# A change to a kernel

A Trainium2 kernel in Tile. Each change is traced through the code before it is run; then its result is given, and at the end why.

## The inputs

From the reference program:

~~~python
kernel_name = 'mk_seq_postln_d2_jaxref_r4_33bc40'
~~~

The reference program's inputs, by name, type and shape:

~~~text
L0_attn_x: float32 [16, 512, 256]
L0_attn_c_attn_w: float32 [768, 256]
L0_attn_c_attn_b: float32 [768]
L0_attn_q2l_w: float32 [32, 16]
L0_attn_q2l_b: float32 [32]
L0_attn_kv2l_w: float32 [32, 16]
L0_attn_kv2l_b: float32 [32]
L0_attn_l2o_w: float32 [16, 32]
L0_attn_l2o_b: float32 [16]
L0_attn_wqk_w: float32 [32, 32]
L0_attn_wqk_b: float32 [32]
L0_attn_cproj_w: float32 [256, 256]
L0_attn_cproj_b: float32 [256]
L0_ffn_w_gate: float32 [704, 256]
L0_ffn_w_up: float32 [704, 256]
L0_ffn_w_down: float32 [256, 704]
L1_attn_norm_w: float32 [256]
L1_attn_a: float32 [16, 64, 64]
L1_attn_b: float32 [16, 16, 64]
L1_attn_c: float32 [16, 64, 16]
L1_attn_skip: float32 [16, 16]
L1_attn_w_out: float32 [256, 256]
L1_attn_b_out: float32 [256]
L1_ffn_W_r: float32 [256, 256]
L1_ffn_W_k: float32 [256, 256]
L1_ffn_W_v: float32 [256, 256]
L1_ffn_mu_r: float32 [256]
L1_ffn_mu_k: float32 [256]
~~~

## The kernel

This version passes the check below. Parts that the changes do not touch are left out, as marked.

~~~python
from contextlib import ExitStack
import numpy as np
import concourse.bass as bass
import concourse.tile as tile
from concourse import mybir
from concourse._compat import with_exitstack
from concourse.masks import make_identity
F32 = mybir.dt.float32
BF16 = mybir.dt.bfloat16
U32 = mybir.dt.uint32
F32R = mybir.dt.float32r
AF = mybir.ActivationFunctionType
ALU = mybir.AluOpType
AX = mybir.AxisListType
PSUM = bass.MemoryType.PSUM
P = 128
B, T, C = 16, 512, 256
NT = T // P
H, HD, L = 16, 16, 32
FF = 704
NFB = 6
LN_EPS = 1e-5
RMS_EPS = 1e-4
QK_SCALE = float(L) ** -0.5
MASKED = -3.0e38
QUARTERS = (((0, 0), (0, 1), (1, 0), (1, 1)), ((0, 0), (1, 0), (0, 1), (1, 1)))
COLS = {}
# ... lines 28 to 31 left out
    COLS[_name] = (sum(n for _, n in COLS.values()), _n)
NCOLS = sum(n for _, n in COLS.values())
def drain(*gens):
    live = [[g, n, 0] for g, n in gens]
    while live:
        live.sort(key=lambda e: e[2] / e[1])
        e = live[0]
        try:
            next(e[0])
            e[2] += 1
        except StopIteration:
            live.remove(e)
@with_exitstack
def tile_kernel(ctx: ExitStack, tc: tile.TileContext, I: dict, out: bass.AP):
    nc = tc.nc
    const = ctx.enter_context(tc.tile_pool(name="const", bufs=1))
    small = ctx.enter_context(tc.tile_pool(name="small", bufs=4))
    ident = const.tile([P, P], F32, name="ident")
    make_identity(nc, ident)
    neg_half = const.tile([P, 4], F32, name="neg_half")
    nc.gpsimd.memset(neg_half, -0.5)
    cols = const.tile([P, NCOLS], F32, name="cols")
    nc.sync.dma_start(cols, I["cols"])
    def col(name, i=0):
        at = COLS[name][0] + i
        return cols[:, at : at + 1]
    xs = tc.dram_tile([B * T, C], F32, name="xs")
    def rstd_of(mv, n, eps):
        ve = small.tile([P, 4], F32, tag="ve", name="ve")
        nc.gpsimd.tensor_scalar(ve[:, :n], mv[:, :n, 1], 1.0, eps, ALU.mult, ALU.add)
        rs = small.tile([P, 4], F32, tag="rstd", name="rstd")
        nc.gpsimd.tensor_tensor(rs[:, :n], ve[:, :n], neg_half[:, :n], ALU.pow)
        return rs
    def stats_into(mv_slice, x):
        st = small.tile([P, 6], F32, tag="bnst", name="bnst")
        nc.vector.bn_stats(st, x)
        nc.vector.bn_aggr(mv_slice, st)
    def layernorm(dst, src):
        mv = small.tile([P, 4, 2], F32, tag="mv", name="mv")
        stats_into(mv[:, 0, :], src)
        rs = rstd_of(mv, 1, LN_EPS)
        nc.vector.tensor_scalar(dst, src, mv[:, 0, 0:1], rs[:, 0:1], ALU.subtract, ALU.mult)
    with ExitStack() as a:
        wts = a.enter_context(tc.tile_pool(name="wts", bufs=1))
        mask = wts.tile([P, T], F32, name="mask")
# ... lines 77 to 81 left out
        cos = wts.tile([P, T], F32, name="cos")
        sin = wts.tile([P, T], F32, name="sin")
        nc.scalar.dma_start(cos, I["cos"])
        nc.scalar.dma_start(sin, I["sin"])
        w1 = wts.tile([P, P], F32, name="w1")
        w2 = wts.tile([P, P], F32, name="w2")
        nc.sync.dma_start(w1, I["bdw"])
        nc.sync.dma_start(w2, I["bdws"])
        nc.vector.tensor_scalar(w1, w1, -QK_SCALE, None, ALU.mult)
        nc.vector.tensor_scalar(w2, w2, QK_SCALE, None, ALU.mult)
        wqkb = wts.tile([P, 1], F32, name="wqkb")
        nc.vector.tensor_scalar(wqkb, col("wqkb"), -QK_SCALE, None, ALU.mult)
        wqk = wts.tile([P, 2, 4, P], F32, name="wqk")
        wv = wts.tile([P, 2, C], F32, name="wv")
        bo = wts.tile([P, C], F32, name="bo")
        cpT = wts.tile([P, 2, C], F32, name="cpT")
        nc.sync.dma_start(cpT, I["cprojT"].rearrange("(n p) c -> p n c", p=P))
        bd = {}
        for k in ("bdq", "bdk", "bdks"):
            bd[k] = wts.tile([P, 256], F32, name=k)
            nc.scalar.dma_start(bd[k], I[k])
        wgT = wts.tile([P, 2, FF], F32, name="wgT")
        wuT = wts.tile([P, 2, FF], F32, name="wuT")
        wdT = wts.tile([P, NFB, C], F32, name="wdT")
        vpad = [wts.tile([P, NT, H, 32], F32, name=f"vpad{i}") for i in range(2)]
        for i in range(2):
            nc.gpsimd.memset(vpad[i], 0.0)
        with ExitStack() as s:
            prep = s.enter_context(tc.tile_pool(name="prep", bufs=1))
            pps = s.enter_context(tc.tile_pool(name="pps", bufs=4, space=PSUM))
            caw = prep.tile([P, 6, C], F32, name="caw")
            nc.sync.dma_start(caw, I["caw"].rearrange("(n p) c -> p n c", p=P))
            bdo = prep.tile([P, 256], F32, name="bdo")
            nc.scalar.dma_start(bdo, I["bdo"])
            rows = prep.tile([1, 512 + C], F32, name="rows")
            nc.sync.dma_start(rows, I["rows"])
            ones = prep.tile([P, P], F32, name="ones")
            nc.gpsimd.memset(ones, 1.0)
            for n in range(4):
                ps = pps.tile([P, 512], F32, tag="pp", name="ps_t")
# ... lines 122 to 125 left out
                nc.any.tensor_copy(
                    wqk[:, :, n, :], ps[:, : 2 * P].rearrange("p (c n) -> p c n", c=2)
                )
            turned = {}
            for k, t in (("k", bd["bdk"]), ("o", bdo)):
                turned[k] = prep.tile([P, 2, P], F32, name=f"turned_{k}")
                ps = pps.tile([P, 512], F32, tag="pp", name="ps_t")
# ... lines 133 to 137 left out
            there = prep.tile([P, P], F32, name="there")
            ps = pps.tile([P, 512], F32, tag="pp", name="ps_g")
# ... lines 140 to 145 left out
            for cc in range(2):
                ps = pps.tile([P, 512], F32, tag="pp", name="ps_w")
# ... lines 148 to 153 left out
            wide = prep.tile([P, 2, P], F32, name="wide")
            for hf in range(2):
                ps = pps.tile([P, 512], F32, tag="pp", name="ps_b")
                nc.tensor.matmul(ps[:, :1], there, col("cab", 4 + hf), start=True, stop=False)
# ... lines 158 to 161 left out
                by = small.tile([P, 1], F32, tag="by", name="by")
                nc.vector.tensor_scalar(by, ps[:, :1], col("l2ob"), None, ALU.add)
                nc.vector.tensor_scalar(wide[:, hf, :], ones, by, None, ALU.mult)
            ps = pps.tile([P, 512], F32, tag="pp", name="ps_bo")
# ... lines 166 to 169 left out
        xin = a.enter_context(tc.tile_pool(name="xin", bufs=2))
        xres = a.enter_context(tc.tile_pool(name="xres", bufs=3))
        att = a.enter_context(tc.tile_pool(name="att", bufs=1))
        stk = a.enter_context(tc.tile_pool(name="stk", bufs=2))
        pp = a.enter_context(tc.tile_pool(name="pp", bufs=6))
        ptp = a.enter_context(tc.tile_pool(name="ptp", bufs=8))
        ffn = a.enter_context(tc.tile_pool(name="ffn", bufs=1))
        ps_s = a.enter_context(tc.tile_pool(name="ps_s", bufs=3, space=PSUM))
        ps_y = a.enter_context(tc.tile_pool(name="ps_y", bufs=1, space=PSUM))
        ps_m = a.enter_context(tc.tile_pool(name="ps_m", bufs=4, space=PSUM))
        def mm(name):
            return ps_m.tile([P, 512], F32, tag="mm", name=name)
        def fp4(dst, x, nb, rows=P):
            n = nb * 16
            sc = ffn.tile([P, 44], F32, tag="q_sc", name="q_sc", bufs=2)[:rows, :nb]
            inv = ffn.tile([P, 44], F32, tag="q_inv", name="q_inv", bufs=2)[:rows, :nb]
            q = ffn.tile([P, FF], F32, tag="q_q", name="q_q", bufs=2)[:rows, :n]
            m = ffn.tile([P, FF], F32, tag="q_m", name="q_m", bufs=2)[:rows, :n]
            def blocks(t):
                return t.rearrange("p (n k) -> p n k", k=16)
            def over(t):
                return t.unsqueeze(2).to_broadcast([rows, nb, 16])
            nc.vector.tensor_reduce(sc, blocks(x), AX.X, ALU.max, apply_absolute_value=True)
            nc.vector.tensor_scalar(sc, sc, 1.0 / 6.0, 1e-12, ALU.mult, ALU.max)
            nc.vector.reciprocal(inv, sc)
            nc.vector.tensor_scalar(inv, inv, 1.0 - 2.0**-23, None, ALU.mult)
            if n > C:
                yield
            nc.vector.tensor_tensor(blocks(q), blocks(x), over(inv), ALU.mult)
            yield
            nc.vector.tensor_scalar(m.bitcast(U32), q.bitcast(U32), 0x7F800000, None, ALU.bitwise_and)
            nc.vector.tensor_scalar(m, m, 1.0, 1.5 * 2.0**22, ALU.max, ALU.mult)
            if n > C:
                yield
            nc.vector.tensor_tensor(q, q, m, ALU.add)
            nc.gpsimd.tensor_tensor(q, q, m, ALU.subtract)
            nc.gpsimd.tensor_tensor(blocks(dst), blocks(q), over(sc), ALU.mult)
        def ffn_weights():
            for name, dst in (("w_gate", wgT), ("w_up", wuT)):
                for r in range(NFB):
                    n = min(P, FF - r * P)
                    w = ffn.tile([P, C], F32, tag="h", name="w", bufs=2)
                    nc.sync.dma_start(w[:n, :], I[name][r * P : r * P + n, :])
                    wq4 = ffn.tile([P, C], F32, tag="hq", name="wq4", bufs=2)
# ... lines 214 to 226 left out
            for r in range(2):
                w = ffn.tile([P, FF], F32, tag="h", name="w", bufs=2)
                nc.sync.dma_start(w, I["w_down"][r * P : r * P + P, :])
                wq4 = ffn.tile([P, FF], F32, tag="hq", name="wq4", bufs=2)
# ... lines 231 to 242 left out
        sum_of = {}
        xT_of, x_of, heads_of, stack_of, y_of = {}, {}, {}, {}, {}
        def load(b):
            xT_of[b] = xin.tile([P, 2, T], F32, tag="xT", name="xT")
            nc.sync.dma_start(xT_of[b], I["xT"][b].rearrange("(n p) t -> p n t", p=P))
        def load_residual(b):
            x = xres.tile([P, NT, C], F32, tag="x", name="x")
            nc.sync.dma_start(x, I["x"][b * T : b * T + T, :].rearrange("(n p) c -> p n c", p=P))
            for j in range(NT):
                nc.gpsimd.tensor_tensor(x[:, j, :], x[:, j, :], bo, ALU.add)
            x_of[b] = x
# ... lines 254 to 268 left out
        def heads(b):
            hs = heads_of[b] = att.tile([P, 4, T], F32, tag="heads", name="heads")
            for n in range(4):
                ps = mm("ps_h")
                for cc in range(2):
                    nc.tensor.matmul(
                        ps, wqk[:, cc, n, :], xT_of[b][:, cc, :], start=cc == 0, stop=cc == 1
                    )
                nc.scalar.activation(hs[:, n, :], ps, AF.Identity, bias=col("cab", n))
                yield 1.7
        def split(x, high, low):
            nc.vector.tensor_scalar(high.bitcast(U32), x.bitcast(U32), 0xFFFFF000, None, ALU.bitwise_and)
            nc.gpsimd.tensor_tensor(low, x, high, ALU.subtract)
        def latents(b, g):
            hs = heads_of[b]
            rs, at = slice(g % 2 * 64, g % 2 * 64 + 64), slice(g % 2 * P, g % 2 * P + P)
            pq = mm("ps_q")
            nc.tensor.matmul(pq, bd["bdq"][rs, at], hs[rs, g // 2, :], start=True, stop=True)
            ct = att.tile([P, T], F32, tag="ct", name="ct")
            st = att.tile([P, T], F32, tag="st", name="st")
            nc.vector.scalar_tensor_tensor(ct, pq, col("q2lb"), cos, ALU.add, ALU.mult)
            nc.vector.scalar_tensor_tensor(st, pq, col("q2lb"), sin, ALU.add, ALU.mult)
            yield 0.65
            pk = mm("ps_k")
            nc.tensor.matmul(pk, bd["bdk"][rs, at], hs[rs, 2 + g // 2, :], start=True, stop=True)
            kc = att.tile([P, T], F32, tag="kc", name="kc")
            nc.vector.scalar_tensor_tensor(kc, pk, col("kv2lb"), cos, ALU.add, ALU.mult)
            pks = mm("ps_ks")
            nc.tensor.matmul(pks, bd["bdks"][rs, at], hs[rs, 2 + g // 2, :], start=True, stop=True)
            ks = att.tile([P, T], F32, tag="ks", name="ks")
            nc.vector.scalar_tensor_tensor(ks, pks, col("kv2lbs"), sin, ALU.add, ALU.mult)
            kr = att.tile([P, T], F32, tag="kr", name="kr")
            kh = att.tile([P, T], F32, tag="kh", name="kh")
            kl = att.tile([P, T], F32, tag="kl", name="kl")
            nc.gpsimd.tensor_tensor(kr, kc, ks, ALU.add)
            split(kr, kh, kl)
            yield 1.2
            pf = mm("ps_qf")
            nc.tensor.matmul(pf, w1, ct, start=True, stop=False)
            nc.tensor.matmul(pf, w2, st, start=False, stop=True)
            qr = att.tile([P, T], F32, tag="qr", name="qr")
            qh = att.tile([P, T], F32, tag="qh", name="qh")
            ql = att.tile([P, T], F32, tag="ql", name="ql")
            nc.scalar.activation(qr, pf, AF.Identity, bias=wqkb)
            split(qr, qh, ql)
            Q = stk.tile([P, 4, T], F32, tag="Q", name="Q")
            K = stk.tile([P, 4, T], F32, tag="K", name="K")
            for h in range(4):
                hr = slice(h * 32, h * 32 + 32)
                for s_, (qq, kk) in enumerate(((qh, kh), (qh, kl), (ql, kh), (ql, kl))):
                    ss = slice(s_ * 32, s_ * 32 + 32)
                    nc.sync.dma_start(K[ss, h, :], kk[hr, :])
                    nc.sync.dma_start(Q[ss, h, :], qq[hr, :])
            stack_of[b, g] = Q, K
            yield 1.8
        def out_projection(b):
            while b not in whole:
                yield None
            x, yT = x_of[b], y_of.pop(b)
            mv = small.tile([P, 4, 2], F32, tag="mv", name="mv")
            for j in range(NT):
                ps = mm("ps_o")
                for hf in range(2):
                    nc.tensor.matmul(
                        ps[:, :C], yT[:, hf, j * P : j * P + P], cpT[:, hf, :],
                        start=hf == 0, stop=hf == 1,
                    )
                nc.vector.tensor_tensor(x[:, j, :], ps[:, :C], x[:, j, :], ALU.add)
                stats_into(mv[:, j, :], x[:, j, :])
                if j < NT - 1:
                    yield 0.45
            rs = rstd_of(mv, 4, LN_EPS)
            for j in range(NT):
                nc.vector.tensor_scalar(
                    x[:, j, :], x[:, j, :], mv[:, j, 0:1], rs[:, j : j + 1],
                    ALU.subtract, ALU.mult,
                )
            yield 0.45
        vector_work = []
        xq_of, hq_of = {}, {}
        def vector_step():
            if vector_work:
                if next(vector_work[0][1], True):
                    vector_work.pop(0)
        def vector_done(key):
            while any(k == key for k, _ in vector_work):
                vector_step()
        def queue(key, gen):
            def steps():
                for _ in gen:
                    yield False
            vector_work.append((key, steps()))
        def quantize(b, j):
            xq_of[b, j] = xq = ffn.tile([P, C], F32, tag="xq", name="xq", bufs=2)
            queue(("x", b, j), fp4(xq, x_of[b][:, j, :], C // 16))
            yield 0.0
        def ffn_up(b, j):
# ... lines 366 to 370 left out
            xqT = ffn.tile([P, 2, P], F32, tag="xqT", name="xqT", bufs=2)
            nc.scalar.copy(xqT.rearrange("p c t -> p (c t)"), ps[:, : 2 * P])
            yield 0.3
            h = ffn.tile([P, FF], F32, tag="h", name="h", bufs=2)
            for f in range(2):
# ... lines 376 to 382 left out
                th = ffn.tile([P, 352], F32, tag="th", name="th", bufs=2)
# ... lines 384 to 386 left out
                if f == 1:
                    hq_of[b, j] = hq = ffn.tile([P, FF], F32, tag="hq", name="hq", bufs=2)
                    queue(("h", b, j), fp4(hq, h, FF // 16))
                yield 2.4
        def ffn_down(b, j):
            vector_done(("h", b, j))
            hq, x = hq_of.pop((b, j)), x_of[b][:, j, :]
            hT = ffn.tile([P, NFB, P], F32, tag="hT", name="hT")
# ... lines 395 to 418 left out
        TILES = [(3, (h,)) for h in range(4)] + [(0, (0, 1, 2, 3))]
        TILES += [(2, (h,)) for h in range(4)] + [(1, (0, 1)), (1, (2, 3))]
        GROUPS = {3: (0, 4), 8: (4, 9), 10: (9, 11)}
        def scores(b, g, k):
            i, hs = TILES[k]
            n = (i + 1) * P
            Q, K = stack_of[b, g]
            S = ps_s.tile([P, T], F32, tag="S", name="S")
            for u, h in enumerate(hs):
                at = u * n
                nc.tensor.matmul(
                    S[:, at : at + n], Q[:, h, i * P : i * P + P].bitcast(F32R),
                    K[:, h, :n].bitcast(F32R), start=True, stop=True,
                )
            w = len(hs)
            nm = small.tile([P, 4], F32, tag="nm", name="nm")
            if g % 2 == 0 and k == 0:
                sum_of[b, g // 2] = small.tile([P, NT, 8], F32, tag="sm", name="sm", bufs=3)
            sm = sum_of[b, g // 2]
            p = pp.tile([P, T], F32, tag="p", name="p")
            for u in range(w):
                at = slice(u * n, u * n + n)
                nc.vector.tensor_tensor_reduce(
                    out=p[:, at], in0=S[:, at], in1=mask[:, T - n :], scale=1.0, scalar=-MASKED,
                    op0=ALU.add, op1=ALU.min, accum_out=nm[:, u : u + 1],
                )
            for u, h in enumerate(hs):
                at = slice(u * n, u * n + n)
                nc.scalar.activation(
                    p[:, at], p[:, at], AF.Exp, bias=nm[:, u : u + 1], scale=-1.0,
                    accum_out=sm[:, i, g % 2 * 4 + h : g % 2 * 4 + h + 1],
                )
            return p
        def turn(k, p):
            i, hs = TILES[k]
            w = len(hs) * (i + 1) * P
            ps = mm("ps_pt")
            for at in range(0, w, P):
                nc.tensor.transpose(ps[:, at : at + P], p[:, at : at + P], ident)
            pT = ptp.tile([P, T], F32, tag="pT", name="pT")
            nc.scalar.copy(pT[:, :w], ps[:, :w])
            return pT
        def weighted(b, g, k0, pTs):
            if g % 2 == 0 and k0 == 0:
                weighted.py = ps_y.tile([P, T], F32, tag="y", name="py")
            py = weighted.py
            if g % 2 == 1 and k0 == 9:
                rc = small.tile([P, NT, 8], F32, tag="rc", name="rc")
                nc.vector.reciprocal(rc, sum_of.pop((b, g // 2)))
                rcx = att.tile([P, NT, 8, 16], F32, tag="rcx", name="rcx")
                nc.gpsimd.tensor_copy(rcx, rc.unsqueeze(3).to_broadcast([P, NT, 8, 16]))
            todo = []
            for k, pT in enumerate(pTs, k0):
                i, hs = TILES[k]
                for u, h in enumerate(hs):
                    for j in range(i + 1):
                        todo.append((i, j, h, pT[:, (u * (i + 1) + j) * P : (u * (i + 1) + j) * P + P]))
            todo.sort(key=lambda e: e[:3])
            for i, j, h, pt in todo:
                r = (g % 2) * 64 + h // 2 * 32
                nc.tensor.matmul(
                    py[r : r + 32, i * P : i * P + P], vpad[b % 2][:, j, g * 4 + h, :], pt,
                    start=j == 0 and h % 2 == 0, stop=j == i and h % 2 == 1, skip_group_check=True,
                )
            if g % 2 == 1 and k0 == 9:
                if g == 1:
                    y_of[b] = att.tile([P, 2, T], F32, tag="yT", name="yT")
                ps = mm("ps_r")
                for i in range(NT):
                    nc.tensor.transpose(
                        ps[:, i * P : i * P + P], rcx[:, i].rearrange("p h d -> p (h d)"), ident
                    )
                rT = att.tile([P, T], F32, tag="rT", name="rT")
                nc.scalar.copy(rT, ps)
                nc.vector.tensor_tensor(y_of[b][:, g // 2, :], py, rT, ALU.mult)
                if g == 3:
                    whole.add(b)
        TASKS = {
# ... lines 497 to 499 left out
        PLAN = [
            "L0.1", "U-2.3", "L0.1", "U-2.3", "L0.1", "D-2.2", *["O-1"] * 4, "Q-1.0", "Q-1.1", "D-2.2",
            "L0.2", "V1", "V1", "L0.2", "V1", "V1", "D-2.3", "U-1.0", "L0.2", "Q-1.2", "U-1.0",
            "L0.3", "D-2.3", "L0.3", "U-1.0", "U-1.1", "Q-1.3", "H1", "H1", "L0.3", "U-1.1", "H1",
# ... lines 504 to 507 left out
        def step(name, args):
            if (name, args) not in tasks:
                tasks[name, args] = TASKS[name](*args)
            return next(tasks[name, args])
        def plan(b):
            todo = []
            for entry in PLAN:
                c, *rest = entry[1:].split(".")
                c = b + int(c)
                if 0 <= c < B:
                    todo.append((entry[0], (c, *map(int, rest))))
                if b == 0 and entry == "U-1.3":
                    todo += [("W", ())] * 30
            return todo
        TIME = {"L": 1.2, "H": 1.7, "V": 0.45, "O": 0.45, "Q": 0.0, "U": 1.7, "D": 1.65, "W": 0.82}
        class Beside:
            def __init__(self, b):
                self.todo = plan(b)
                self.pace = sum(TIME[n] for n, _ in self.todo) / (8 * len(TILES))
                self.left = 0.0
            def half_slot(self):
                vector_step()
                self.left = min(self.left + self.pace, 3.0)
                while self.left > 0 and self.todo:
                    t = step(*self.todo[0])
                    if t is None:
                        return
                    self.left -= t
                    self.todo.pop(0)
            def rest(self):
                while self.todo:
                    if step(*self.todo[0]) is not None:
                        self.todo.pop(0)
        with tc.manual_schedule(engines={mybir.EngineType.PE}):
# ... lines 542 to 545 left out
            slots = [(b, g, k) for b in range(B) for g in range(4) for k in range(len(TILES))]
            ps_of, pts_of = {}, {}
            beside = None
            def finish(n):
                if 0 <= n < len(slots):
                    pts_of[n] = turn(slots[n][2], ps_of.pop(n))
                n -= 1
                if 0 <= n < len(slots):
                    b, g, k = slots[n]
                    if k in GROUPS:
                        k0, k1 = GROUPS[k]
                        weighted(b, g, k0, [pts_of.pop(n - k + q) for q in range(k0, k1)])
            for n, (b, g, k) in enumerate(slots):
                if g == 0 and k == 0:
                    if beside:
                        beside.rest()
                    if b + 1 < B:
                        load(b + 1)
                    if b > 0:
                        load_residual(b)
                    beside = Beside(b)
                ps_of[n] = scores(b, g, k)
                beside.half_slot()
                finish(n - 2)
                beside.half_slot()
            for n in range(len(slots) - 2, len(slots) + 1):
                finish(n)
# ... lines 573 to 575 left out
    wts = ctx.enter_context(tc.tile_pool(name="wts2", bufs=1))
    otp = ctx.enter_context(tc.tile_pool(name="otp", bufs=2))
    histc = ctx.enter_context(tc.tile_pool(name="hist", bufs=2))
    wk2 = ctx.enter_context(tc.tile_pool(name="wk2", bufs=2))
    ps_u = ctx.enter_context(tc.tile_pool(name="ps_u", bufs=3, space=PSUM))
    ps_m = ctx.enter_context(tc.tile_pool(name="ps_m2", bufs=2, space=PSUM))
    def mm2(name):
        return ps_m.tile([P, 512], F32, tag="mm", name=name)
    ta = wts.tile([P, 2, 4, P], F32, name="ta")
    wb = wts.tile([P, 4, 2, 2, P], F32, name="wb")
    nc.gpsimd.memset(wb, 0.0)
    wc = wts.tile([P, 4, 2, 32], F32, name="wc")
    nc.gpsimd.memset(wc, 0.0)
    for par, quarters in enumerate(QUARTERS):
# ... lines 590 to 605 left out
    for k in ("woutT", "wrT", "wkT", "wvT"):
        sq[k] = wts.tile([P, 2, C], F32, name=k)
        nc.sync.dma_start(sq[k], I[k].rearrange("(n p) c -> p n c", p=P))
    bout = wts.tile([P, C], F32, name="bout")
    nc.sync.dma_start(bout, I["bout"].to_broadcast([P, C]))
    nc.vector.tensor_scalar(bout, bout, 0.5, None, ALU.mult)
    carry = wts.tile([P, 2, B], F32, name="carry")
    nc.gpsimd.memset(carry, 0.0)
    TS, RING = 16, 64
    xt = wts.tile([P, 2, RING, B], F32, name="xt")
    def in_ring(g, t0):
        at = (t0 - g * 4) % RING
        cut = min(TS, RING - at)
        return [(0, at, cut)] + ([(cut, 0, TS - cut)] if cut < TS else [])
    def tokens(p):
        return xs[p * 2 * P : p * 2 * P + 2 * P, :].rearrange("(i p) c -> p i c", p=P)
    def normed(p):
        x = wk2.tile([P, 2, C], F32, tag="x", name="x")
        nc.sync.dma_start(x, tokens(p))
        xn = wk2.tile([P, 2, C], F32, tag="xn", name="xn")
        ss = small.tile([P, 2], F32, tag="ss", name="ss")
# ... lines 627 to 632 left out
        rs = small.tile([P, 2], F32, tag="rs", name="rs")
# ... lines 634 to 637 left out
        ps = turned(mm2("ps_xn"), xn)
# ... lines 639 to 645 left out
    def turned(ps, x):
        ps = ps.rearrange("p (c t) -> p c t", c=2)
        for i in range(2):
            for cc in range(2):
                nc.tensor.transpose(
                    ps[:, cc, i * P : i * P + P], x[:, i, cc * P : cc * P + P], ident
                )
        return ps
    def normalized(dst, src, mv):
        rs = rstd_of(mv, 2, LN_EPS)
        for i in range(2):
            nc.vector.tensor_scalar(
                dst[:, i, :], src[:, i, :], mv[:, i, 0:1], rs[:, i : i + 1],
                ALU.subtract, ALU.mult,
            )
    x3_of, mix_of, ka_of, th_of = {}, {}, {}, {}
    def product(dst, left, right, first):
        for c in range(2):
            cs = slice(c * 64, c * 64 + 64)
            nc.tensor.matmul(dst[cs], left[:, cs], right, start=first, stop=not first)
    def out_of_recurrence(p):
        x = wk2.tile([P, 2, C], F32, tag="xm", name="xm")
        nc.sync.dma_start(x, tokens(p))
        nc.gpsimd.tensor_tensor(x, x, bout.unsqueeze(1).to_broadcast([P, 2, C]), ALU.add)
        x3 = x3_of[p] = wk2.tile([P, 2, C], F32, tag="x3", name="x3", bufs=3)
        mv = small.tile([P, 4, 2], F32, tag="mv", name="mv")
        ps, ot = mm2("ps_a"), ot_of.pop(p)
# ... lines 673 to 684 left out
    def mixes(p):
        ps = turned(mm2("ps_x3"), x3_of[p])
        xT = wk2.tile([P, 2, B + 2 * P], F32, tag="x3T", name="x3T")
# ... lines 688 to 690 left out
        d = wk2.tile([P, 2, 2 * P], F32, tag="d", name="d")
        nc.vector.tensor_tensor(d, xT[:, :, B:], xT[:, :, : 2 * P], ALU.subtract)
        for mu in ("muk", "mur"):
            mx = mix_of[p, mu] = wk2.tile([P, 2, 2 * P], F32, tag=mu, name=mu)
# ... lines 695 to 699 left out
    def key(p):
        ps, mx = mm2("ps_k"), mix_of.pop((p, "muk"))
        ka = ka_of[p] = wk2.tile([P, 2, 2 * P], F32, tag="ka", name="ka")
        for dc in range(2):
            own = slice(dc * 2 * P, dc * 2 * P + 2 * P)
            for cc in range(2):
                product(ps[:, own], sq["wkT"][:, cc, dc * P : dc * P + P], mx[:, cc, :], cc == 0)
                if cc == 0:
                    yield 0.43
            nc.vector.tensor_scalar(ka[:, dc, :], ps[:, own], 0.0, None, ALU.max)
            nc.gpsimd.tensor_tensor(ka[:, dc, :], ka[:, dc, :], ka[:, dc, :], ALU.mult)
            yield 0.43
    def gate(p):
        ps, mx = mm2("ps_rr"), mix_of.pop((p, "mur"))
        th = th_of[p] = wk2.tile([P, 2, C], F32, tag="th2", name="th2")
        for i in range(2):
            own = slice(i * C, i * C + C)
            for cc in range(2):
                product(ps[:, own], mx[:, cc, i * P : i * P + P], sq["wrT"][:, cc, :], cc == 0)
                if cc == 0:
                    yield 0.43
            nc.scalar.activation(th[:, i, :], ps[:, own], AF.Tanh, scale=0.5)
            yield 0.43
    def value(p):
        ps, ka, th, x3 = mm2("ps_kv"), ka_of.pop(p), th_of.pop(p), x3_of.pop(p)
        mv = small.tile([P, 4, 2], F32, tag="mv", name="mv")
# ... lines 726 to 740 left out
        o = wk2.tile([P, 2, C], F32, tag="o", name="o")
# ... lines 742 to 746 left out
    hist = [
        [wts.tile([P, 8, 2, 64], F32, name=f"hist{g}{i}") for i in range(2)] for g in range(2)
# ... lines 749 to 767 left out
    def read_out(p):
        ot = ot_of[p] = otp.tile([P, 2, TS * B], F32, tag="ot", name="ot")
# ... lines 770 to 788 left out
        t0, _, u = us[g]
# ... lines 790 to 809 left out
    def beside(M):
        todo = []
        p, old = M - 1, M - 2
        if M == 0:
            todo += [("N", 1)] * 2
        for name, i in (
            ("N", M + 2), *[("K", old)] * 4, *[("G", old)] * 4, ("R", p), ("N", M + 2),
            *[("A", p)] * 4, *[("V", old)] * 2, ("M", p), *[("V", old)] * 2,
        ):
            if 0 <= i < T // TS:
                todo.append((name, i))
        return todo
    TIME = {"N": 0.22, "K": 0.43, "G": 0.43, "R": 1.2, "A": 0.43, "V": 0.43, "M": 0.45}
    KIND = {
# ... lines 824 to 826 left out
    def step(name, i):
        if (name, i) not in tasks:
            tasks[name, i] = KIND[name](i)
        return next(tasks[name, i])
    with tc.manual_schedule(engines={mybir.EngineType.PE}):
        for _ in normed(0):
# ... lines 833 to 843 left out
        pieces.sort(key=lambda e: (e[0] if e[2] else -9, e[1], e[2]))
        making = {}
        def make_inputs(until):
            while pieces and pieces[0][0] <= until:
                _, g, t0, n = pieces.pop(0)
                if (g, t0) not in making:
                    u = ps_u.tile([P, 2, 8, 64], F32, tag="u", name="u")
                    making[g, t0] = (u, inputs(u, g, t0, n))
                next(making[g, t0][1])
        todo, left, pace = [], 0.0, 0.0
        def some(more):
            nonlocal left
            left += more
            while left > 0 and todo:
                left -= step(*todo.pop(0))
        for t in range(T):
            if t % 16 == 0:
# ... lines 861 to 864 left out
                for g in range(2):
                    clean[t // 16, g] = histc.tile([P, 16, 2, 2, B], F32, tag=f"c{g}", name=f"c{g}")
# ... lines 867 to 899 left out
def _layouts(i):
    f = {k: np.asarray(v) for k, v in i.items()}
    def diag(blocks, r, c):
        n = len(blocks)
        d = np.zeros((n * r, n * c), np.float32)
        for k, x in enumerate(blocks):
            d[k * r : k * r + r, k * c : k * c + c] = x
        return d
    def columns(v):
        return v.reshape(-1, P).T
# ... lines 910 to 913 left out
    o = {
# ... lines 915 to 924 left out
        "rows": np.concatenate([np.tile(f["L0_attn_kv2l_b"], H), f["L0_attn_cproj_b"]])[None],
# ... lines 926 to 943 left out
    parts = {
        "cab": columns(f["L0_attn_c_attn_b"]),
        "q2lb": columns(np.tile(f["L0_attn_q2l_b"], 4)),
        "kv2lb": columns(np.tile(f["L0_attn_kv2l_b"], 4)),
        "kv2lbs": columns(np.tile(f["L0_attn_kv2l_b"][swap], 4)),
        "wqkb": columns(np.tile(f["L0_attn_wqk_b"], 4)),
        "l2ob": columns(np.tile(f["L0_attn_l2o_b"], 8)),
# ... lines 951 to 959 left out
    o["cos"] = np.tile(np.repeat(np.cos(ang), 2, axis=0), (4, 1))
    o["sin"] = np.tile(np.repeat(np.sin(ang), 2, axis=0) * np.tile(sign, L // 2)[:, None], (4, 1))
    return {k: np.ascontiguousarray(v, np.float32) for k, v in o.items()}
def kernel(**inputs):
# ... lines 964 to 967 left out
    for name, a in _layouts(inputs).items():
        arrays[f"in_{name}_dram"] = a
        aps[name] = nc.dram_tensor(
            f"in_{name}_dram", a.shape, mybir.dt.from_np(a.dtype), kind="ExternalInput"
        ).ap()
    out = nc.dram_tensor("out_0_dram", (B * T, C), F32, kind="ExternalOutput").ap()
# ... lines 974 to 978 left out
~~~

## The check

Each version is built for the chip and then run in the instruction-level simulator with its race detector on. The run must end, and the outputs must be finite and agree with the reference within bounds. A version can fail by a data race, a semaphore race, a deadlock, NaN or inf, wrong values, a read of memory that it has not written, or a refusal by the build. The simulator fills memory that was never written with NaN and refuses most reads of bytes that still belong to an earlier tile. Tile gives a tile its slot at its first write; tiles of one tag take their slots in the order in which the code first writes them, while other ready work may be reordered; a deadlock over slots is found when the kernel is built.

## Change 1, to the kernel above

~~~diff
--- before.py
+++ after.py
@@ -84,11 +84,8 @@
         nc.scalar.dma_start(cos, I["cos"])
         nc.scalar.dma_start(sin, I["sin"])
         w1 = wts.tile([P, P], F32, name="w1")
-        w2 = wts.tile([P, P], F32, name="w2")
         nc.sync.dma_start(w1, I["bdw"])
-        nc.sync.dma_start(w2, I["bdws"])
         nc.vector.tensor_scalar(w1, w1, -QK_SCALE, None, ALU.mult)
-        nc.vector.tensor_scalar(w2, w2, QK_SCALE, None, ALU.mult)
         wqkb = wts.tile([P, 1], F32, name="wqkb")
         nc.vector.tensor_scalar(wqkb, col("wqkb"), -QK_SCALE, None, ALU.mult)
         wqk = wts.tile([P, 2, 4, P], F32, name="wqk")
@@ -100,6 +97,18 @@
         for k in ("bdq", "bdk", "bdks"):
             bd[k] = wts.tile([P, 256], F32, name=k)
             nc.scalar.dma_start(bd[k], I[k])
+        bd["bdqs"] = wts.tile([P, 256], F32, name="bdqs")
+        q2lbs = wts.tile([P, 1], F32, name="q2lbs")
+        for i in range(2):
+            nc.gpsimd.tensor_copy(bd["bdqs"][:, i::2], bd["bdq"][:, 1 - i :: 2])
+            at = COLS["q2lb"][0]
+            nc.sync.dma_start(q2lbs[i::2, :], I["cols"][1 - i :: 2, at : at + 1])
+        cabk = wts.tile([P, 2], F32, name="cabk")
+        for i in range(2):
+            at = COLS["cab"][0] + 2
+            nc.vector.tensor_copy(
+                cabk[i * 64 : i * 64 + 64, :], cols[64 - i * 64 : 128 - i * 64, at : at + 2]
+            )
         wgT = wts.tile([P, 2, FF], F32, name="wgT")
         wuT = wts.tile([P, 2, FF], F32, name="wuT")
         wdT = wts.tile([P, NFB, C], F32, name="wdT")
@@ -123,9 +132,10 @@
                     nc.tensor.transpose(
                         ps[:, cc * P : cc * P + P], caw[:, n, cc * P : cc * P + P], ident
                     )
-                nc.any.tensor_copy(
-                    wqk[:, :, n, :], ps[:, : 2 * P].rearrange("p (c n) -> p c n", c=2)
-                )
+                to = wqk[:, :, n, :].rearrange("p c (h d) -> p c h d", h=2)
+                of = ps[:, : 2 * P].rearrange("p (c h d) -> p c h d", c=2, h=2)
+                for hf in range(2):
+                    nc.any.tensor_copy(to[:, :, hf, :], of[:, :, 1 - hf if n > 1 else hf, :])
             turned = {}
             for k, t in (("k", bd["bdk"]), ("o", bdo)):
                 turned[k] = prep.tile([P, 2, P], F32, name=f"turned_{k}")
@@ -170,13 +180,11 @@
         xin = a.enter_context(tc.tile_pool(name="xin", bufs=2))
         xres = a.enter_context(tc.tile_pool(name="xres", bufs=3))
         att = a.enter_context(tc.tile_pool(name="att", bufs=1))
-        stk = a.enter_context(tc.tile_pool(name="stk", bufs=2))
-        pp = a.enter_context(tc.tile_pool(name="pp", bufs=6))
-        ptp = a.enter_context(tc.tile_pool(name="ptp", bufs=8))
+        pp = a.enter_context(tc.tile_pool(name="pp", bufs=9))
+        ptp = a.enter_context(tc.tile_pool(name="ptp", bufs=14))
         ffn = a.enter_context(tc.tile_pool(name="ffn", bufs=1))
-        ps_s = a.enter_context(tc.tile_pool(name="ps_s", bufs=3, space=PSUM))
         ps_y = a.enter_context(tc.tile_pool(name="ps_y", bufs=1, space=PSUM))
-        ps_m = a.enter_context(tc.tile_pool(name="ps_m", bufs=4, space=PSUM))
+        ps_m = a.enter_context(tc.tile_pool(name="ps_m", bufs=7, space=PSUM))
         def mm(name):
             return ps_m.tile([P, 512], F32, tag="mm", name=name)
         def fp4(dst, x, nb, rows=P):
@@ -274,53 +282,38 @@
                     nc.tensor.matmul(
                         ps, wqk[:, cc, n, :], xT_of[b][:, cc, :], start=cc == 0, stop=cc == 1
                     )
-                nc.scalar.activation(hs[:, n, :], ps, AF.Identity, bias=col("cab", n))
+                bias = col("cab", n) if n < 2 else cabk[:, n - 2 : n - 1]
+                nc.scalar.activation(hs[:, n, :], ps, AF.Identity, bias=bias)
                 yield 1.7
-        def split(x, high, low):
-            nc.vector.tensor_scalar(high.bitcast(U32), x.bitcast(U32), 0xFFFFF000, None, ALU.bitwise_and)
-            nc.gpsimd.tensor_tensor(low, x, high, ALU.subtract)
         def latents(b, g):
             hs = heads_of[b]
-            rs, at = slice(g % 2 * 64, g % 2 * 64 + 64), slice(g % 2 * P, g % 2 * P + P)
-            pq = mm("ps_q")
-            nc.tensor.matmul(pq, bd["bdq"][rs, at], hs[rs, g // 2, :], start=True, stop=True)
-            ct = att.tile([P, T], F32, tag="ct", name="ct")
-            st = att.tile([P, T], F32, tag="st", name="st")
-            nc.vector.scalar_tensor_tensor(ct, pq, col("q2lb"), cos, ALU.add, ALU.mult)
-            nc.vector.scalar_tensor_tensor(st, pq, col("q2lb"), sin, ALU.add, ALU.mult)
-            yield 0.65
-            pk = mm("ps_k")
-            nc.tensor.matmul(pk, bd["bdk"][rs, at], hs[rs, 2 + g // 2, :], start=True, stop=True)
-            kc = att.tile([P, T], F32, tag="kc", name="kc")
-            nc.vector.scalar_tensor_tensor(kc, pk, col("kv2lb"), cos, ALU.add, ALU.mult)
-            pks = mm("ps_ks")
-            nc.tensor.matmul(pks, bd["bdks"][rs, at], hs[rs, 2 + g // 2, :], start=True, stop=True)
-            ks = att.tile([P, T], F32, tag="ks", name="ks")
-            nc.vector.scalar_tensor_tensor(ks, pks, col("kv2lbs"), sin, ALU.add, ALU.mult)
-            kr = att.tile([P, T], F32, tag="kr", name="kr")
-            kh = att.tile([P, T], F32, tag="kh", name="kh")
-            kl = att.tile([P, T], F32, tag="kl", name="kl")
-            nc.gpsimd.tensor_tensor(kr, kc, ks, ALU.add)
-            split(kr, kh, kl)
-            yield 1.2
-            pf = mm("ps_qf")
-            nc.tensor.matmul(pf, w1, ct, start=True, stop=False)
-            nc.tensor.matmul(pf, w2, st, start=False, stop=True)
-            qr = att.tile([P, T], F32, tag="qr", name="qr")
-            qh = att.tile([P, T], F32, tag="qh", name="qh")
-            ql = att.tile([P, T], F32, tag="ql", name="ql")
-            nc.scalar.activation(qr, pf, AF.Identity, bias=wqkb)
-            split(qr, qh, ql)
-            Q = stk.tile([P, 4, T], F32, tag="Q", name="Q")
-            K = stk.tile([P, 4, T], F32, tag="K", name="K")
-            for h in range(4):
-                hr = slice(h * 32, h * 32 + 32)
-                for s_, (qq, kk) in enumerate(((qh, kh), (qh, kl), (ql, kh), (ql, kl))):
-                    ss = slice(s_ * 32, s_ * 32 + 32)
-                    nc.sync.dma_start(K[ss, h, :], kk[hr, :])
-                    nc.sync.dma_start(Q[ss, h, :], qq[hr, :])
-            stack_of[b, g] = Q, K
-            yield 1.8
+            def pair(turned):
+                for k, part, half in (("q", g // 2, g % 2), ("k", 2 + g // 2, 1 - g % 2)):
+                    rs = slice(half * 64, half * 64 + 64)
+                    ps = mm(f"ps_{k}{turned}")
+                    nc.tensor.matmul(
+                        ps, bd[f"bd{k}{turned}"][rs, half * P : half * P + P], hs[rs, part, :],
+                        start=True, stop=True,
+                    )
+                    yield k, ps
+            of = {}
+            for k, ps in pair(""):
+                of[k] = att.tile([P, T], F32, tag=f"{k}c", name=f"{k}c", bufs=1 if k == "q" else 2)
+                bias = col("q2lb" if k == "q" else "kv2lb")
+                nc.vector.scalar_tensor_tensor(of[k], ps, bias, cos, ALU.add, ALU.mult)
+            yield 0.86
+            for k, ps in pair("s"):
+                x = att.tile([P, T], F32, tag=f"{k}s", name=f"{k}s")
+                bias = q2lbs if k == "q" else col("kv2lbs")
+                nc.vector.scalar_tensor_tensor(x, ps, bias, sin, ALU.add, ALU.mult)
+                nc.gpsimd.tensor_tensor(of[k], of[k], x, ALU.add)
+            yield 0.86
+            ps = mm("ps_qf")
+            nc.tensor.matmul(ps, w1, of["q"], start=True, stop=True)
+            qr = att.tile([P, T], F32, tag="qr", name="qr", bufs=2)
+            nc.scalar.activation(qr, ps, AF.Identity, bias=wqkb)
+            stack_of[b, g] = qr, of["k"]
+            yield 0.86
         def out_projection(b):
             while b not in whole:
                 yield None
@@ -416,91 +409,98 @@
             if j == NT - 1:
                 x_of.pop(b)
             yield 2.6
-        TILES = [(3, (h,)) for h in range(4)] + [(0, (0, 1, 2, 3))]
-        TILES += [(2, (h,)) for h in range(4)] + [(1, (0, 1)), (1, (2, 3))]
-        GROUPS = {3: (0, 4), 8: (4, 9), 10: (9, 11)}
-        def scores(b, g, k):
-            i, hs = TILES[k]
-            n = (i + 1) * P
-            Q, K = stack_of[b, g]
-            S = ps_s.tile([P, T], F32, tag="S", name="S")
-            for u, h in enumerate(hs):
-                at = u * n
-                nc.tensor.matmul(
-                    S[:, at : at + n], Q[:, h, i * P : i * P + P].bitcast(F32R),
-                    K[:, h, :n].bitcast(F32R), start=True, stop=True,
-                )
-            w = len(hs)
-            nm = small.tile([P, 4], F32, tag="nm", name="nm")
-            if g % 2 == 0 and k == 0:
-                sum_of[b, g // 2] = small.tile([P, NT, 8], F32, tag="sm", name="sm", bufs=3)
-            sm = sum_of[b, g // 2]
-            p = pp.tile([P, T], F32, tag="p", name="p")
-            for u in range(w):
-                at = slice(u * n, u * n + n)
-                nc.vector.tensor_tensor_reduce(
-                    out=p[:, at], in0=S[:, at], in1=mask[:, T - n :], scale=1.0, scalar=-MASKED,
-                    op0=ALU.add, op1=ALU.min, accum_out=nm[:, u : u + 1],
-                )
-            for u, h in enumerate(hs):
-                at = slice(u * n, u * n + n)
-                nc.scalar.activation(
-                    p[:, at], p[:, at], AF.Exp, bias=nm[:, u : u + 1], scale=-1.0,
-                    accum_out=sm[:, i, g % 2 * 4 + h : g % 2 * 4 + h + 1],
-                )
-            return p
-        def turn(k, p):
-            i, hs = TILES[k]
-            w = len(hs) * (i + 1) * P
+        BLOCKS = (((3, 0),), ((2, 0),), ((1, 0), (0, 2 * P)))
+        PLACE = ((0, 0), (1, 0), (1, 1), (0, 1))
+        def scores(b, g, n):
+            q, k = stack_of[b, g]
+            S = [mm("S") for _ in range(4)]
+            for i, at in BLOCKS[n]:
+                w = (i + 1) * P
+                for h in range(4):
+                    rs = slice(h * 32, h * 32 + 32)
+                    nc.tensor.matmul(
+                        S[h][:, at : at + w], q[rs, i * P : i * P + P], k[rs, :w],
+                        start=True, stop=True,
+                    )
+            if n == 0:
+                sum_of[b, g] = small.tile([P, 2, 2, 4], F32, tag="sm", name="sm", bufs=3)
+            ps = [pp.tile([P, T], F32, tag="p", name="p") for _ in range(4)]
+            for h in range(4):
+                for i, at in BLOCKS[n]:
+                    own = slice(at, at + (i + 1) * P)
+                    nm = small.tile([P, 1], F32, tag="nm", name="nm", bufs=12)
+                    half, cb = PLACE[i]
+                    nc.vector.tensor_tensor_reduce(
+                        out=ps[h][:, own], in0=S[h][:, own], in1=mask[:, T - (i + 1) * P :],
+                        scale=1.0, scalar=-MASKED, op0=ALU.add, op1=ALU.min, accum_out=nm,
+                    )
+                    nc.scalar.activation(
+                        ps[h][:, own], ps[h][:, own], AF.Exp, bias=nm, scale=-1.0,
+                        accum_out=sum_of[b, g][:, cb, half, h : h + 1],
+                    )
+            return ps
+        def turn(n, p):
+            w = sum(i + 1 for i, _ in BLOCKS[n]) * P
             ps = mm("ps_pt")
             for at in range(0, w, P):
                 nc.tensor.transpose(ps[:, at : at + P], p[:, at : at + P], ident)
             pT = ptp.tile([P, T], F32, tag="pT", name="pT")
             nc.scalar.copy(pT[:, :w], ps[:, :w])
             return pT
-        def weighted(b, g, k0, pTs):
-            if g % 2 == 0 and k0 == 0:
-                weighted.py = ps_y.tile([P, T], F32, tag="y", name="py")
-            py = weighted.py
-            if g % 2 == 1 and k0 == 9:
-                rc = small.tile([P, NT, 8], F32, tag="rc", name="rc")
-                nc.vector.reciprocal(rc, sum_of.pop((b, g // 2)))
-                rcx = att.tile([P, NT, 8, 16], F32, tag="rcx", name="rcx")
-                nc.gpsimd.tensor_copy(rcx, rc.unsqueeze(3).to_broadcast([P, NT, 8, 16]))
-            todo = []
-            for k, pT in enumerate(pTs, k0):
-                i, hs = TILES[k]
-                for u, h in enumerate(hs):
-                    for j in range(i + 1):
-                        todo.append((i, j, h, pT[:, (u * (i + 1) + j) * P : (u * (i + 1) + j) * P + P]))
-            todo.sort(key=lambda e: e[:3])
-            for i, j, h, pt in todo:
-                r = (g % 2) * 64 + h // 2 * 32
-                nc.tensor.matmul(
-                    py[r : r + 32, i * P : i * P + P], vpad[b % 2][:, j, g * 4 + h, :], pt,
-                    start=j == 0 and h % 2 == 0, stop=j == i and h % 2 == 1, skip_group_check=True,
-                )
-            if g % 2 == 1 and k0 == 9:
-                if g == 1:
+        undivided = []
+        def weighted(b, g, pTs):
+            if g % 2 == 0:
+                weighted.py = ps_y.tile([P, 2, 2, P], F32, tag="y", name="py")
+            py = weighted.py[:, g % 2]
+            rc = small.tile([P, 16], F32, tag="rc", name="rc")
+            nc.vector.reciprocal(rc, sum_of.pop((b, g)).rearrange("p c e h -> p (c e h)"))
+            rcx = att.tile([P, 2, P], F32, tag="rcx", name="rcx")
+            nc.gpsimd.tensor_copy(
+                rcx.rearrange("p c (n d) -> p (c n) d", d=16),
+                rc.unsqueeze(2).to_broadcast([P, 16, 16]),
+            )
+            quarters = [[], [], [], []]
+            for n, blocks in enumerate(BLOCKS):
+                for i, at in blocks:
+                    for h in range(4):
+                        for j in range(i + 1):
+                            pt = pTs[n * 4 + h][:, at + j * P : at + j * P + P]
+                            quarters[PLACE[i][0] * 2 + h // 2].append((i, j, h, pt))
+            for q in quarters:
+                q.sort(key=lambda e: e[:3])
+            for four in zip(*quarters):
+                for q, (i, j, h, pt) in enumerate(four):
+                    nc.tensor.matmul(
+                        py[q * 32 : q * 32 + 32, PLACE[i][1], :], vpad[b % 2][:, j, g * 4 + h, :], pt,
+                        start=j == 0 and h % 2 == 0, stop=j == i and h % 2 == 1,
+                        skip_group_check=True,
+                    )
+            undivided.append((b, g, py, rcx))
+        def divide():
+            for b, g, py, rcx in undivided:
+                if g == 0:
                     y_of[b] = att.tile([P, 2, T], F32, tag="yT", name="yT")
                 ps = mm("ps_r")
-                for i in range(NT):
-                    nc.tensor.transpose(
-                        ps[:, i * P : i * P + P], rcx[:, i].rearrange("p h d -> p (h d)"), ident
-                    )
-                rT = att.tile([P, T], F32, tag="rT", name="rT")
-                nc.scalar.copy(rT, ps)
-                nc.vector.tensor_tensor(y_of[b][:, g // 2, :], py, rT, ALU.mult)
+                for cb in range(2):
+                    nc.tensor.transpose(ps[:, cb * P : cb * P + P], rcx[:, cb, :], ident)
+                rT = att.tile([P, 2, P], F32, tag="rT", name="rT")
+                nc.scalar.copy(rT.rearrange("p c t -> p (c t)"), ps[:, : 2 * P])
+                to = y_of[b][g % 2 * 64 : g % 2 * 64 + 64, g // 2, :]
+                to = to.rearrange("p (i t) -> p i t", t=P)
+                for half, blocks in enumerate((slice(0, 4, 3), slice(1, 3))):
+                    hs = slice(half * 64, half * 64 + 64)
+                    nc.vector.tensor_tensor(to[:, blocks, :], py[hs], rT[hs], ALU.mult)
                 if g == 3:
                     whole.add(b)
+            undivided.clear()
         TASKS = {
             "L": latents, "H": heads, "V": values, "O": out_projection, "Q": quantize,
             "U": ffn_up, "D": ffn_down, "W": ffn_weights,
         }
         PLAN = [
-            "L0.1", "U-2.3", "L0.1", "U-2.3", "L0.1", "D-2.2", *["O-1"] * 4, "Q-1.0", "Q-1.1", "D-2.2",
+            "L0.1", "U-2.3", "L0.1", "U-2.3", "D-2.2", "L0.1", *["O-1"] * 4, "Q-1.0", "Q-1.1", "D-2.2",
             "L0.2", "V1", "V1", "L0.2", "V1", "V1", "D-2.3", "U-1.0", "L0.2", "Q-1.2", "U-1.0",
-            "L0.3", "D-2.3", "L0.3", "U-1.0", "U-1.1", "Q-1.3", "H1", "H1", "L0.3", "U-1.1", "H1",
+            "L0.3", "D-2.3", "L0.3", "U-1.0", "U-1.1", "L0.3", "H1", "Q-1.3", "H1", "U-1.1", "H1",
             "U-1.1", "H1", "D-1.0", "U-1.2", "L1.0", "D-1.0", "L1.0", "U-1.2", "D-1.1", "L1.0", "U-1.2",
             "D-1.1", "U-1.3",
         ]
@@ -519,11 +519,11 @@
                 if b == 0 and entry == "U-1.3":
                     todo += [("W", ())] * 30
             return todo
-        TIME = {"L": 1.2, "H": 1.7, "V": 0.45, "O": 0.45, "Q": 0.0, "U": 1.7, "D": 1.65, "W": 0.82}
+        TIME = {"L": 0.86, "H": 1.7, "V": 0.45, "O": 0.45, "Q": 0.0, "U": 1.7, "D": 1.65, "W": 0.82}
         class Beside:
             def __init__(self, b):
                 self.todo = plan(b)
-                self.pace = sum(TIME[n] for n, _ in self.todo) / (8 * len(TILES))
+                self.pace = sum(TIME[n] for n, _ in self.todo) / (4 * len(BLOCKS) * 8)
                 self.left = 0.0
             def half_slot(self):
                 vector_step()
@@ -543,33 +543,33 @@
             load_residual(0)
             for name, args in [("H", (0,))] * 4 + [("V", (0,))] * 4 + [("L", (0, 0))] * 3:
                 step(name, args)
-            slots = [(b, g, k) for b in range(B) for g in range(4) for k in range(len(TILES))]
-            ps_of, pts_of = {}, {}
-            beside = None
-            def finish(n):
-                if 0 <= n < len(slots):
-                    pts_of[n] = turn(slots[n][2], ps_of.pop(n))
-                n -= 1
-                if 0 <= n < len(slots):
-                    b, g, k = slots[n]
-                    if k in GROUPS:
-                        k0, k1 = GROUPS[k]
-                        weighted(b, g, k0, [pts_of.pop(n - k + q) for q in range(k0, k1)])
-            for n, (b, g, k) in enumerate(slots):
-                if g == 0 and k == 0:
-                    if beside:
-                        beside.rest()
-                    if b + 1 < B:
-                        load(b + 1)
-                    if b > 0:
-                        load_residual(b)
-                    beside = Beside(b)
-                ps_of[n] = scores(b, g, k)
-                beside.half_slot()
-                finish(n - 2)
-                beside.half_slot()
-            for n in range(len(slots) - 2, len(slots) + 1):
-                finish(n)
+            slots = [(b, g, n) for b in range(B) for g in range(4) for n in range(len(BLOCKS))]
+            pTs, before, beside = [], None, None
+            for slot in slots + [None]:
+                if slot:
+                    b, g, n = slot
+                    if g == 0 and n == 0:
+                        if beside:
+                            beside.rest()
+                        if b + 1 < B:
+                            load(b + 1)
+                        if b > 0:
+                            load_residual(b)
+                        beside = Beside(b)
+                    ps = scores(b, g, n)
+                for h in range(4):
+                    beside.half_slot()
+                    if before:
+                        (b, g, n), old = before
+                        pTs.append(turn(n, old[h]))
+                    if h == 1:
+                        divide()
+                    beside.half_slot()
+                if before and before[0][2] == len(BLOCKS) - 1:
+                    weighted(*before[0][:2], pTs)
+                    pTs = []
+                before = (slot, ps) if slot else None
+            divide()
             beside.rest()
             for b in (B, B + 1):
                 Beside(b).rest()
~~~

### Trace

1. The diff, hunk by hunk.
   - `w2` and its DMA and scaling are removed.
   - `bdqs`, `q2lbs` and `cabk` are added in `wts`.
   - `wqk` for n=2,3 is evacuated with its 64-column halves swapped.
   - Pools: `stk` and `ps_s` go, `pp` becomes 9, `ptp` 14, `ps_m` 7.
   - `heads` takes its bias from `cabk` for n>1.
   - `latents` is rewritten. Its tags are `qc` (1), `kc` (2), `qs` (1), `ks` (1) and `qr` (2), and its psum comes from `mm`.
   - `scores`, `turn` and `weighted` are rewritten. S is now four `mm` tiles, and `divide` is new.
   - PLAN is reordered, `TIME["L"]` is 0.86, the pace divisor is 96, and the main loop is new.

2. Do the new constants hold the right values? `bdqs[:, i::2]` takes `bdq[:, 1-i::2]` and `q2lbs` gets the pairwise-swapped bias; both are fully written over i=0,1. `cabk[0:64]` takes `cols[64:128]` and the reverse, matching the swapped k rows. The k rows of an even g now sit at 64:128, and `half = 1 - g % 2` reads them there. The algebra also agrees: the old `w2` carried the opposite sign because sin sat on the unswapped element, while now q·cos + swap(q)·sin goes through `w1` alone. Nothing wrong in values here.

3. Is the placement in `weighted` and `divide` consistent? `PLACE` gives i=0→(0,0), 1→(1,0), 2→(1,1), 3→(0,1). Quarters 0,1 hold i=0 and 3 (2+8 matmuls); quarters 2,3 hold i=1 and 2 (4+6). All have 10, so `zip` drops none. Each quarter finishes one (i) group before the next `start`, and the Trainium skill's PSUM page says `first_mm` clears bits per bank × quadrant, not data, so finished sums survive. `slice(0,4,3)` pairs cb 0,1 with i=0,3, and `slice(1,3)` with 1,2. `rcx` row e·64+h·16+d matches the py rows. These agree.

4. Can SBUF slots for p and pT run out? Eight p are live at most, against 9. Twelve pT are consumed by `weighted` before the next group's first turn, against 14. Both fit.

5. PSUM: 7 + 1 banks is 8, which fits. But S now shares the `mm` banks with `latents`. Can banks be held by evacuations that wait for a later PE instruction? PE order is fixed by `manual_schedule`, so this has to be counted at b=0, where the plan is short of U, D and O.

6. Plan for b=0: L0.1×3, L0.2, V, V, L0.2, V, V, L0.2, L0.3×3, H×4, L1.0×3, then W×30. Total: 12·0.86 + 4·0.45 + 4·1.7 + 30·0.82 = 10.32 + 1.8 + 6.8 + 24.6 = 43.52. The pace is 43.52/96 = 0.4533 per half slot. A step is issued at the first half slot m where 0.4533·m exceeds the time already spent. The yields of `values` are left out; they are taken as 0.45 from TIME, and step 9 checks how much that matters. Slot s issues its scores before half slot 8s+1.

7. First trips.
   - L0.2 first has 2.58 before it, so m=6. It writes `kc(0,2)`, the third `kc` with `bufs=2`. Its slot is that of `kc(0,0)`, still read by scores slots 1 and 2. Its `ps_k` bank stays held.
   - L0.2 third (6.10, m=14) needs a `qr` slot; `qr(0,0)` is also read until slot 2, so `ps_qf` is held.
   - L0.3 first (6.96, m=16) holds another `ps_k`.
   - Slot 2 is issued before m=17: 3 banks held, 4 free, 4 S needed. It fits exactly, and slot 2 frees `kc(0,0)` and `qr(0,0)`, so the (0,2) latents finish.

8. Middle trip.
   - L0.3 second (7.82, m=18) evacuates to `ks`, which `kc(0,2)`'s add has freed. `ks(0,3)` then waits to be added to `kc(0,3)`.
   - `kc(0,3)` needs the slot of `kc(0,1)`, which scores slots 3, 4 and 5 read.
   - L0.3 third (8.68, m=20): `qr(0,3)` needs the slot of `qr(0,1)`, also read until slot 5.
   - Held from here: `ps_k(0,3)` and `ps_qf(0,3)`. Slots 3 and 4 find 5 banks and proceed. H1 takes 9.54 to 16.34 and its banks drain through ScalarE.

9. L1.0 before slot 5 (issued before m=41, budget 18.13).
   - First step at 16.34, m=37: `kc(1,0)` comes after `kc(0,3)` in its tag, so `ps_k(1,0)` is held. That makes three.
   - Second step at 17.20, m=38: `ks` has one slot, occupied by `ks(0,3)`, whose only reader `nc.gpsimd.tensor_tensor(of[k], of[k], x, ALU.add)` waits for `kc(0,3)`. So `ps_ks(1,0)` is held. That makes four. The q banks drain, since `qc` and `qs` are free.
   - Third step at 18.06, m=40: `qr(1,0)` is behind `qr(0,3)`, so `ps_qf(1,0)` is the fifth.
   
   Even without the third step, four are held; the second has 0.93 of margin, so a modest difference in V's yields does not alter that.

10. Slot 5 is `scores(0, 1, 2)`, the last reader of `kc(0,1)` and `qr(0,1)`. BLOCKS[2] writes i=1 into S[0]..S[3] first, and only then i=0. With 5 of 7 banks held, two are free (three if the third step came later). No S can be released early, because S[0] still awaits its i=0 matmul, which follows S[3]'s i=1 in PE order. So S[2] or S[3] has no bank. Could another bank return? Earlier S and `ps_pt` banks have drained already, and the held ones wait on `kc(0,1)` or `qr(0,1)`, freed only when slot 5's matmuls finish. This is a closed circle.

11. Would another order escape it? PE cannot take slot 5's matmuls ahead of the latents, because its order is the code's. `kc(0,2)` cannot give up its slot either, since scores(0,2) comes later still. In the old kernel S had its own `ps_s` banks, so held `mm` banks could not starve `scores`.

12. Remaining places. `y_of[b]` is first written at slot 4 of a batch. The O steps for b-1 start after the divide for g=3 at slot 1 and are traced about half slot 15 to 18 in steady state, so `yT` has its release in time. The last `divide()` precedes the final `rest()`, so `whole` has 15 and that loop ends. The four row tiles of `scores` write separate banks, which the skill's TensorE and PSUM pages require of concurrent row tiles.

13. Weighing: values, placement and the SBUF slots for p and pT hold. The bank count at b=0 is a cycle on any schedule that keeps PE order, met early and at slot allocation, before any number could be wrong. Forecast: the build finds a deadlock over the `mm` slots, with S of scores(0,1,2) waiting on latents that wait for that same scores. The remaining doubt is the unseen yields.

Verdict before the run: it deadlocks (chance of passing: 14 in 100).

### Result

The version deadlocked.

~~~text
DeadlockException: Deadlock detected!
Tile wq4_844 (needed by I-858, InstTensorTensor from kernel.py::214) is waiting for a slot of tag 'hq' of pool 'ffn' (bufs=2); all of that tag's slots are held by wq4_759, wq4_792.
Tile w_1046 (needed by I-1047, InstDMACopy from kernel.py::220) is waiting for a slot of tag 'h' of pool 'ffn' (bufs=2); all of that tag's slots are held by w_1004, w_902.
Tile q_sc_905 (needed by I-909, InstTensorReduce from kernel.py::200) is waiting for a slot of tag 'q_sc' (without tag= or offset=, a tile's tag is its name) of pool 'ffn' (bufs=2); all of that tag's slots are held by q_sc_845, q_sc_878.
Tile x_4190 (needed by I-4191, InstDMACopy from kernel.py::258) is waiting for a slot of tag 'x' (without tag= or offset=, a tile's tag is its name) of pool 'xres' (bufs=3); all of that tag's slots are held by x_1524, x_224, x_2809.
Tile kc_438 (needed by I-439, InstTensorScalarPtr from kernel.py::303) is waiting for a slot of tag 'kc' (without tag= or offset=, a tile's tag is its name) of pool 'att' (bufs=2); all of that tag's slots are held by kc_322, kc_344.
Tile qr_504 (needed by I-505, InstActivation from kernel.py::314) is waiting for a slot of tag 'qr' (without tag= or offset=, a tile's tag is its name) of pool 'att' (bufs=2); all of that tag's slots are held by qr_336, qr_423.
Tile xT_4188 (needed by I-4189, InstDMACopy from kernel.py::255) is waiting for a slot of tag 'xT' (without tag= or offset=, a tile's tag is its name) of pool 'xin' (bufs=2); all of that tag's slots are held by xT_1522, xT_2807.
Tile ks_697 (needed by I-698, InstTensorScalarPtr from kernel.py::308) is waiting for a slot of tag 'ks' (without tag= or offset=, a tile's tag is its name) of pool 'att' (bufs=1); all of that tag's slots are held by ks_493.
[cut]
~~~

## Trying a fix

Steps 8 to 10 found it. kc_438 is kc(0,3), waiting behind kc_322 and kc_344, those of (0,1) and (0,2); qr_504 is qr(0,3), behind qr_336 and qr_423. ks_697, of (1,0), waits behind ks_493. The first batch must delay L1.0 until slot 5 has been issued.

~~~diff
--- before.py
+++ after.py
@@ -517,5 +517,5 @@
                 if 0 <= c < B:
                     todo.append((entry[0], (c, *map(int, rest))))
-                if b == 0 and entry == "U-1.3":
+                if b == 0 and entry == "Q-1.3":
                     todo += [("W", ())] * 30
             return todo
~~~

The 30 W steps now follow the first H1, so L1.0 starts after 40.94 of 43.52, near half slot 91; slot 5 is issued before 41 and slot 8 before 65. At slot 5 two banks stay held and five remain for four S tiles. Everything up to L0.3, including the exact fit at slot 2, is unchanged. Batch 1 by the same count holds two at most before slot 5. The left-out yields and later faults remain the risk. Chance of passing: 77 in 100.

The patched version passed the check.

The run confirms that issuing the 30 W steps before L1.0 breaks the circle; the patched version was not run on a chip. It cures the fault at the price of issuing L1.0, and the last three of the four H1 steps, later in the first batch. "The first batch must delay L1.0" is too strong: more slots for `kc` and `qr`, if SBUF has room, are another place to mend. The half-slot numbers take the pace from `TIME` and the yields of `latents` and `heads` from the code; those of `values` and `ffn_weights` stand in left-out lines and were taken from `TIME`.

## Why change 1 failed

The deciding rule comes from code and message: a slot returns only after its tile's last reader, and a PSUM bank only after its evacuation, which may itself wait for a slot. Before the change `scores` had its own `ps_s` banks, and it read `Q` and `K` copies in `stk`, so the latents' `kc` was free after the add into `kr`, and `qr` after its split. Held `mm` banks could not take the banks of its S tiles.

On a chip. The build stops while the instructions are being ordered, so no program exists and nothing reaches a chip.

The trace in hindsight. Steps 7 to 10 decided it. The message confirms the three exhausted tags, and the passing run agrees: with `kc`, `qr` and `ks` sized as before, moving L1.0 behind the W steps was enough. The printed part of the message is cut before any line on the tag `mm`, so the bank count and step 10's exact slot of `scores` rest on the code. Step 11's last sentence goes too far: in the old kernel held `mm` banks could not take an S bank, but an earlier PE instruction that waits for an `mm` bank would still hold back the later matmuls of `scores`.

Step 6's sum recounts to 43.52, and 43.52/96 to 0.4533. The patched version keeps that pace, since only the order of the steps changes. Step 12 leaned partly on left-out yields.

To carry over. When score tiles are moved into the PSUM pool that also serves a producer running ahead, count the banks held by evacuations waiting for SBUF slots that only later TensorE work, in fixed order, will free.
